# A change to a kernel

A Trainium2 kernel in Tile for eight cores. Each change is traced through the code before it is run; then its result is given, and at the end why.

## The inputs

From the reference program:

~~~python
kernel_name = 'mk_flamingo_gated_d1_seqx_r4_7b8cae'
~~~

The reference program's inputs, by name, type and shape, before any split over the cores:

~~~text
x: bfloat16 [4, 512, 512]
ctx_1024: bfloat16 [4, 512, 256]
g_xattn: bfloat16 [1]
g_ffn: bfloat16 [1]
L0_xattn_Wq: bfloat16 [128, 256]
L0_xattn_bq: bfloat16 [128]
L0_xattn_Wk: bfloat16 [128, 256]
L0_xattn_bk: bfloat16 [128]
L0_ffn_weight: bfloat16 [512, 512]
L0_ffn_gamma: bfloat16 [512]
L0_ffn_beta: bfloat16 [512]
L0_ffn_ln_weight: bfloat16 [512]
L0_ffn_ln_bias: bfloat16 [512]
~~~

## The kernel

This version passes the check below.

~~~python
from contextlib import ExitStack
import concourse.bass as bass
from concourse import mybir
from concourse.kernels.custom_comms.operand import get_peer_info
from concourse.libnrt import PhysicalAddress
from concourse.replica_groups import logical_to_physical_core_id
F32 = mybir.dt.float32
BF = mybir.dt.bfloat16
ACT = mybir.ActivationFunctionType
ALU = mybir.AluOpType
AX = mybir.AxisListType
ET = mybir.EngineType
P = 128
SMALL = 132
EPS = 1e-5
def input_shard_spec():
    return {
        "x": (("core_a", "core_b"), "hbm", None),
        "ctx_1024": (("core_a", "core_b"), None, None),
        "L0_ffn_weight": (("core_b", "hbm"), None),
        "L0_ffn_gamma": (("core_b", "hbm"),),
    }
def bits(m):
    return bin(m).count("1")
def four(mask, k):
    assert mask == 0xFFFF
    return 0xF << (4 * k)
class Arm:
    def __init__(self, arm):
        self.r = arm.logical % 8
        self.h = self.r % 2
        base = arm.logical - self.r
        self.pas = [PhysicalAddress.from_phys(logical_to_physical_core_id(base + q)) for q in range(8)]
        self.pa = arm.pa
    def to(self, q):
        return get_peer_info(self.pa, self.pas[q])
    def mask(self, src, dst):
        return get_peer_info(self.pas[src], self.pas[dst]).peer_dma_mask
def kernel(tc, ins, outs):
    nc = tc.nc
    x = ins["x"][0]
    ctx = ins["ctx_1024"][0]
    out = outs[0]
    with ExitStack() as es:
        sb = es.enter_context(tc.sbuf_pool(name="sb", bufs=1))
        ps = es.enter_context(tc.psum_pool(name="ps", bufs=1))
        es.enter_context(tc.manual_schedule())
        def pst(tag, shape=None, dt=F32):
            return ps.tile(shape or [P, 512], dt, name=tag, tag=tag, bufs=4 if tag == "pp" else 1)
        def t(shape, dt, name):
            return sb.tile(shape, dt, name=name)
        ctx_sb = t([P, 4, 256], BF, "ctx_sb")
        wq_sb = t([P, 256], BF, "wq_sb")
        wk_sb = t([P, 256], BF, "wk_sb")
        x_sb = t([P, 2, 512], BF, "x_sb")
        w_sb = t([P, 512], BF, "w_sb")
        bq_sb = t([P, 1], BF, "bq_sb")
        gam = t([P, 1], BF, "gam")
        lnr = t([12, P], BF, "lnr")
        lnw = t([P, 256], BF, "lnw")
        crow = t([P, 512], BF, "crow")
        g2 = t([P, 2], BF, "g2")
        nc.scalar.preload_act_table(ACT.Exp)
        zero = t([P, 512], BF, "zero")
        nc.vector.memset(zero[:], 0.0)
        nc.vector.memset(crow[:], 0.0)
        ident = t([P, P], BF, "ident")
        nc.gpsimd.memset(ident[:], 0.0)
        nc.gpsimd.dma_start(out=wk_sb[:], in_=ins["L0_xattn_Wk"][:, :])
        nc.gpsimd.dma_start(out=bq_sb[:], in_=ins["L0_xattn_bq"][:].rearrange("(p o) -> p o", o=1))
        nc.gpsimd.affine_select(
            out=ident[:], in_=ident[:], compare_op=ALU.not_equal, fill=1.0, base=0,
            pattern=[[-1, P]], channel_multiplier=1,
        )
        nc.gpsimd.dma_start(out=g2[:, 1:2], in_=ins["g_ffn"][:].partition_broadcast(P))
        nc.gpsimd.dma_start(out=gam[:], in_=ins["L0_ffn_gamma"][:].rearrange("(p o) -> p o", o=1))
        nc.gpsimd.dma_start(out=g2[:, 0:1], in_=ins["g_xattn"][:].partition_broadcast(P))
        for a in tc.SwitchCoreId([ET.SP], n=128):
            h = Arm(a).h
            hs = (h, 1 - h)
            def load_ctx(s):
                nc.sync.dma_start(
                    out=ctx_sb[:, 2 * s : 2 * s + 2],
                    in_=ctx[hs[s] * 256 : hs[s] * 256 + 256, :].rearrange("(j p) c -> p j c", p=P),
                )
            def load_x(i, s):
                nc.sync.dma_start(
                    out=x_sb[:, i, s * 256 : s * 256 + 256],
                    in_=x[i * P : (i + 1) * P, hs[s] * 256 : hs[s] * 256 + 256],
                )
            load_ctx(0)
            nc.sync.dma_start(out=wq_sb[:], in_=ins["L0_xattn_Wq"][:, :])
            load_ctx(1)
            nc.sync.dma_start(out=w_sb[:], in_=ins["L0_ffn_weight"][:, :])
            load_x(0, 0)
            load_x(0, 1)
            for k, nm in enumerate(("L0_ffn_ln_weight", "L0_ffn_ln_bias")):
                nc.sync.dma_start(out=lnr[4 * k : 4 * k + 4, :], in_=ins[nm][:].rearrange("(c p) -> c p", p=P))
            lnw_half = lambda s: ins["L0_ffn_ln_weight"][hs[s] * 256 : hs[s] * 256 + 256]
            for s in range(2):
                nc.sync.dma_start(
                    out=lnr[8 + 2 * s : 10 + 2 * s, :], in_=lnw_half(s).rearrange("(c p) -> c p", p=P)
                )
            load_x(1, 0)
            load_x(1, 1)
            nc.sync.dma_start(out=lnw[:], in_=lnw_half(1).partition_broadcast(P))
            for s in range(2):
                nc.sync.dma_start(
                    out=crow[2:3, s * 256 : s * 256 + 256],
                    in_=ins["L0_ffn_beta"][hs[s] * 256 : hs[s] * 256 + 256].rearrange("(o c) -> o c", o=1),
                )
        ones_b = t([P, P], BF, "ones_b")
        nc.vector.memset(ones_b[:], 1.0)
        mhalf = t([P, 1], F32, "mhalf")
        nc.vector.memset(mhalf[:], -0.5)
        z3 = t([P, P], BF, "z3")
        nc.vector.memset(z3[:], 0.0)
        dm3 = t([P, 2, P], BF, "dm3")
        nc.vector.memset(dm3[:], 0.0)
        slab = t([P, 512], BF, "slab")
        wmax = t([P, 1], BF, "wmax")
        small = t([2, SMALL], BF, "small")
        nc.vector.memset(small[:], 0.0)
        smr = t([2, 4, SMALL], BF, "smr")
        WT = t([P, 4, 512], BF, "WT")
        aown = [t([P, 4, P], BF, f"aown{i}") for i in range(2)]
        aoth = [t([P, 4, P], BF, f"aoth{i}") for i in range(2)]
        mine = [t([P, 512], BF, f"mine{i}") for i in range(2)]
        gath = [[t([P, 2, 512], BF, f"gath{i}_{k}") for k in range(4)] for i in range(2)]
        shared = [WT[:], smr[:], aoth[0][:], aoth[1][:]] + [gath[i][k][:] for i in range(2) for k in range(4)]
        cc = es.enter_context(tc.collective(replica_groups=[list(range(8))], shared_outs=shared, sems=19))
        sW, sM, sA, lS, sO = cc.sems[0], cc.sems[1], cc.sems[2:4], cc.sems[4], cc.sems[5:]
        def keep_warm(n, o):
            for _ in range(n):
                nc.tensor.matmul(o, lhsT=zero[:, :P], rhs=zero[:], start=True, stop=True)
        tg = t([P, 2], F32, "tg")
        xs = t([P, 2, 512], BF, "xs")
        xsT = [t([P, 4, P], BF, f"xsT{i}") for i in range(2)]
        st = t([P, 2, 2, 6], F32, "st")
        mv = t([P, 2, 2], F32, "mv")
        rs = t([P, 2], F32, "rs")
        nmean = t([P, 2], F32, "nmean")
        def power(o, var, eps):
            nc.gpsimd.tensor_scalar(out=o, in0=var, scalar1=1.0, scalar2=eps, op0=ALU.mult, op1=ALU.add)
            nc.gpsimd.tensor_tensor(out=o, in0=o, in1=mhalf[:], op=ALU.pow)
        def x_half(i, s):
            nc.vector.bn_stats(st[:, i, s], x_sb[:, i, s * 256 : s * 256 + 256])
        def x_mean(i):
            nc.vector.bn_aggr(mv[:, i], st[:, i])
        def x_rstd(i):
            power(rs[:, i : i + 1], mv[:, i, 1:2], EPS)
            nc.gpsimd.tensor_tensor(out=rs[:, i : i + 1], in0=rs[:, i : i + 1], in1=tg[:, 0:1], op=ALU.mult)
            nc.gpsimd.tensor_scalar(
                out=nmean[:, i : i + 1], in0=mv[:, i, 0:1], scalar1=-1.0, scalar2=0.0, op0=ALU.mult, op1=ALU.add
            )
        def x_scale(i):
            nc.vector.tensor_scalar(
                out=xs[:, i], in0=x_sb[:, i], scalar1=mv[:, i, 0:1], scalar2=rs[:, i : i + 1],
                op0=ALU.subtract, op1=ALU.mult,
            )
        def x_transpose(i, px):
            for c in range(4):
                nc.tensor.transpose(px[:, c, :], xs[:, i, c * P : (c + 1) * P], ident[:])
        def w_max():
            nc.vector.tensor_reduce(out=wmax[:], in_=w_sb[:], axis=AX.X, op=ALU.max, apply_absolute_value=True)
        ctxT = t([P, 2, 4, P], BF, "ctxT")
        def ctx_transposes(s):
            pc = pst("pp", [P, 2, 2, P], BF)
            for c in range(2):
                for j in range(2):
                    nc.tensor.transpose(pc[:, c, j, :], ctx_sb[:, 2 * s + j, c * P : (c + 1) * P], ident[:])
            return pc
        keep_warm(4, pst("mi")[:])
        pc = ctx_transposes(0)
        nc.vector.tensor_copy(ctxT[:, :, 0:2], pc[:])
        M = t([P, 2, 256], BF, "M")
        u = t([P, 2], F32, "u")
        pM = [pst("pp", [P, 256]), pst("pp", [P, 256])]
        for c in range(2):
            nc.tensor.matmul(pM[c][:], lhsT=wq_sb[:, c * P : (c + 1) * P], rhs=wk_sb[:], start=True, stop=True)
        nc.scalar.copy(M[:, 0], pM[0][:])
        nc.vector.tensor_copy(M[:, 1], pM[1][:])
        pc = ctx_transposes(1)
        nc.vector.tensor_copy(ctxT[:, :, 2:4], pc[:])
        pu = pst("mi", [P, 2])
        for c in range(2):
            nc.tensor.matmul(pu[:, c : c + 1], lhsT=wk_sb[:, c * P : (c + 1) * P], rhs=bq_sb[:], start=True, stop=True)
        nc.scalar.copy(u[:], pu[:])
        nc.scalar.activation(out=tg[:, 1:2], in_=g2[:, 1:2], func=ACT.Tanh)
        GT = t([P, 2, 256], BF, "GT")
        pG = [pst("pp", [P, 2, P]), pst("pp", [P, 2, P])]
        for k in range(2):
            for c in range(2):
                nc.tensor.matmul(
                    pG[k][:], lhsT=M[:, c, k * P : (k + 1) * P], rhs=ctxT[:, c, 0:2], start=c == 0, stop=c == 1
                )
        for k in range(2):
            nc.scalar.activation(
                out=GT[:, k], in_=pG[k][:].rearrange("c j p -> c (j p)"), func=ACT.Identity, bias=u[:, k : k + 1]
            )
        w_max()
        x_half(0, 0)
        x_half(0, 1)
        x_mean(0)
        p_sb = t([P, 2, 512], BF, "p_sb")
        nmax = t([P, 2], F32, "nmax")
        ssum = t([P, 2], F32, "ssum")
        rsum = t([P, 2], F32, "rsum")
        diag = t([P, 2, P], BF, "diag")
        pe = [pst("pp"), pst("pp")]
        def energies(i, c):
            nc.tensor.matmul(pe[i][:], lhsT=GT[:, c, i * P : (i + 1) * P], rhs=ctxT[:, c], start=c == 0, stop=c == 1)
        def row_max(i):
            nc.vector.tensor_reduce(out=nmax[:, i : i + 1], in_=pe[i][:], axis=AX.X, op=ALU.max, negate=True)
        def row_exp(i):
            nc.scalar.activation(
                out=p_sb[:, i, :], in_=pe[i][:], func=ACT.Exp, bias=nmax[:, i : i + 1], accum_out=ssum[:, i : i + 1]
            )
        def row_inv(i):
            nc.vector.reciprocal(rsum[:, i : i + 1], ssum[:, i : i + 1])
        def row_diag(i):
            nc.vector.tensor_scalar(
                out=diag[:, i, :], in0=ident[:], scalar1=rsum[:, i : i + 1], scalar2=None, op0=ALU.mult
            )
        def att_transpose(i, cs, pa):
            for c in cs:
                nc.tensor.matmul(
                    pa[:, c - cs[0], :], lhsT=p_sb[:, i, c * P : (c + 1) * P], rhs=diag[:, i], start=True, stop=True
                )
        sg = t([P, 512], BF, "sg")
        gs = t([P, 1], F32, "gs")
        gdiag = t([P, P], BF, "gdiag")
        nc.scalar.activation(out=sg[:], in_=w_sb[:], func=ACT.Sign)
        nc.scalar.activation(out=tg[:, 0:1], in_=g2[:, 0:1], func=ACT.Tanh)
        nc.gpsimd.tensor_tensor(out=gs[:], in0=gam[:], in1=tg[:, 1:2], op=ALU.mult)
        nc.gpsimd.tensor_scalar(
            out=gdiag[:], in0=ident[:], scalar1=gs[:, 0:1], scalar2=1.0, op0=ALU.mult, op1=ALU.mult
        )
        energies(0, 0)
        energies(1, 0)
        energies(0, 1)
        energies(1, 1)
        pf = pst("f1", [P, 4, P])
        for c in range(4):
            nc.tensor.matmul(pf[:, c, :], lhsT=sg[:, c * P : (c + 1) * P], rhs=gdiag[:], start=True, stop=True)
        pl = pst("mi", [P, 12], BF)
        nc.tensor.transpose(pl[:], lnr[:], ident[0:12, 0:12])
        pm = pst("f0", [1, P], BF)
        nc.tensor.transpose(pm[:], wmax[:], ident[:])
        nc.scalar.copy(slab[:], pf[:].rearrange("k c o -> k (c o)"))
        x_rstd(0)
        row_max(0)
        row_max(1)
        row_exp(0)
        row_exp(1)
        lncb = t([P, 2, 4], BF, "lncb")
        lnwc = t([P, 4], F32, "lnwc")
        nc.vector.tensor_copy(lncb[:].rearrange("p a c -> p (a c)"), pl[:, 0:8])
        nc.vector.tensor_reduce(out=small[0:1, P : P + 1], in_=pm[:], axis=AX.X, op=ALU.max)
        row_inv(0)
        nc.vector.tensor_copy(lnwc[:], pl[:, 8:12])
        row_diag(0)
        x_scale(0)
        pcs = pst("pt", [2, P])
        for c in range(4):
            nc.tensor.matmul(
                pcs[:], lhsT=lncb[:, :, c], rhs=slab[:, c * P : (c + 1) * P], start=c == 0, stop=c == 3
            )
        nc.scalar.copy(small[:, 0:P], pcs[:])
        def die_sends(m, pieces_for):
            tr = []
            for k in range(4):
                q = m.r // 4 * 4 + k
                i = m.to(q)
                j = m.r % 4
                pieces = pieces_for(
                    (j + 2 * (q % 2)) % 4, q % 2,
                    lambda ap, sem, i=i: bass.Dst(ap, rid=i.peer_routing_id, pnc=i.peer_pid, write_sem=sem.sem),
                )
                tr.append(bass.RemoteDMATransfer(dma_engine_mask=four(i.peer_dma_mask, (k + j) % 4), pieces=pieces))
            return tr
        def slab_pieces(j, odd, dst):
            if not odd:
                return [([slab[:]], [dst(WT[:, j], sW)])]
            return [
                ([slab[:, 0:256]], [dst(WT[:, j, 256:512], sW)]),
                ([slab[:, 256:512]], [dst(WT[:, j, 0:256], sW)]),
            ]
        def small_pieces(j, odd, dst):
            return [([small[:]], [dst(smr[:, j], sM)])]
        for a in tc.SwitchCoreId([ET.Pool], n=128):
            cc.remote_dma_fused(die_sends(Arm(a), slab_pieces), local_sem=lS)
        for a in tc.SwitchCoreId([ET.Pool], n=128):
            cc.remote_dma_fused(die_sends(Arm(a), small_pieces), local_sem=lS)
        row_inv(1)
        nc.vector.tensor_copy(z3[0:1, 2:3], tg[0:1, 1:2])
        row_diag(1)
        pa = pst("f1", [P, 4, P])
        att_transpose(0, range(4), pa)
        nc.scalar.copy(aown[0][:], pa[:])
        px = pst("f0", [P, 4, P], BF)
        x_transpose(0, px)
        nc.vector.tensor_copy(xsT[0][:], px[:])
        x1c = [t([P, 512], BF, f"x1c{i}") for i in range(2)]
        x1T = [t([P, 4, P], BF, f"x1T{i}") for i in range(2)]
        x1b = [t([P, 512], F32, f"x1b{i}") for i in range(2)]
        st2 = t([P, 2, 2, 6], F32, "st2")
        mv2 = t([P, 2, 2], F32, "mv2")
        r2 = t([P, 2], F32, "r2")
        dmr = t([P, 2, P], BF, "dmr")
        z3r = t([P, P], BF, "z3r")
        pp = [[None, None], [None, None]]
        pff = [None, None]
        def nch(c, k):
            return k if c < 2 else (k + 2) % 4
        def wchunk(c):
            return WT[:, :, c * P : (c + 1) * P]
        def flat(ap):
            return ap.rearrange("l c m -> l (c m)")
        def x1_start(i, s):
            pp[i][s] = pst("pp", [P, 2, P])
            nc.tensor.matmul(
                flat(pp[i][s][:]), lhsT=ident[:], rhs=x_sb[:, i, s * 256 : s * 256 + 256], start=True, stop=False
            )
        def x1_chunk(i, c):
            for k in range(4):
                nc.tensor.matmul(
                    pp[i][c // 2][:, c % 2], lhsT=xsT[i][:, k], rhs=att[c][:, nch(c, k)], start=False,
                    stop=c % 2 == 1 and k == 3,
                )
        def x1_centre(i, s):
            o, p = x1c[i][:, s * 256 : s * 256 + 256], flat(pp[i][s][:])
            if s == 0 or i == 1:
                nc.scalar.activation(out=o, in_=p, func=ACT.Identity, bias=nmean[:, i : i + 1])
            else:
                nc.vector.scalar_tensor_tensor(
                    out=o, in0=p, scalar=mv[:, i, 0:1], in1=lnw[:], op0=ALU.subtract, op1=ALU.mult
                )
        def x1_stats(i, s):
            nc.vector.bn_stats(st2[:, i, s], flat(pp[i][s][:]))
        def x1_transpose(i, s, tag):
            pt = pst(tag, [P, 2, P], BF)
            for c in range(2):
                m = s * 256 + c * P
                nc.tensor.transpose(pt[:, c], x1c[i][:, m : m + P], ident[:])
            return pt
        def x1T_copy(i, k, pt):
            w = lnwcs if i else lnwc
            nc.scalar.mul(x1T[i][:, k], pt[:, k % 2], w[:, k : k + 1])
        pa = [pst("pt", [P, 2, P]), pst("mi", [P, 2, P])]
        for g in range(2):
            att_transpose(1, range(2 * g, 2 * g + 2), pa[g])
        nc.scalar.copy(aown[1][:, 0:2], pa[0][:])
        nc.vector.tensor_copy(aown[1][:, 2:4], pa[1][:])
        for a in tc.SwitchCoreId([ET.Pool], n=128):
            m = Arm(a)
            i = m.to(m.r ^ 1)
            for s in range(2):
                cc.remote_dma(
                    aoth[s][:], aown[s][:], remote_sem=sA[s], pid=i.peer_pid, routing_id=i.peer_routing_id,
                    dma_engine_mask=i.peer_dma_mask, local_sem=lS,
                )
        att = aown + aoth
        def ffn_chunk(i, c, g=None):
            o, w = (pff[0], wchunk(c)) if g is None else (pff[1][g], wchunk(c)[:, 2 * g : 2 * g + 2])
            nc.tensor.matmul(o[:], lhsT=x1T[i][:, c], rhs=w, start=c == 0, stop=False)
        def stats(i):
            nc.vector.bn_aggr(mv2[:, i], st2[:, i])
            if i:
                nc.vector.tensor_scalar(
                    out=dm3[:, 1, 0:1], in0=mv[:, 1, 0:1], scalar1=mv2[:, 1, 0:1], scalar2=sc[:, 0:1],
                    op0=ALU.subtract, op1=ALU.mult,
                )
            else:
                nc.vector.tensor_tensor(out=dm3[:, 0, 0:1], in0=mv[:, 0, 0:1], in1=mv2[:, 0, 0:1], op=ALU.subtract)
            power(r2[:, i : i + 1], mv2[:, i, 1:2], EPS * EPS / (1 + EPS))
        def r2_scale(i):
            nc.gpsimd.tensor_tensor(out=r2[:, i : i + 1], in0=r2[:, i : i + 1], in1=sc[:], op=ALU.mult)
        def mean_row(i, tag):
            pd = pst(tag, [P, P])
            nc.tensor.matmul(pd[:], lhsT=dm3[:, i], rhs=ident[:], start=True, stop=True)
            nc.scalar.copy(dmr[:, i], pd[:])
        def residual(i, s):
            cols = slice(s * 256, s * 256 + 256)
            nc.vector.tensor_tensor(out=x1b[i][:, cols], in0=flat(pp[i][s][:]), in1=bias[:, cols], op=ALU.add)
        def part(i, g):
            o = (pff[0] if g is None else pff[1][g])[:].rearrange("l j o -> l (j o)")
            return o, slice(0, 512) if g is None else slice(g * 256, g * 256 + 256)
        def finish_mean(i, g=None):
            o, cols = part(i, g)
            nc.tensor.matmul(o, lhsT=dmr[:, i], rhs=crow[:, cols], start=False, stop=True)
        def finish(i, g=None):
            o, cols = part(i, g)
            nc.vector.scalar_tensor_tensor(
                out=mine[i][:, cols], in0=o, scalar=r2[:, i : i + 1], in1=x1b[i][:, cols], op0=ALU.mult, op1=ALU.add
            )
        ov = out.rearrange("b (h i p) m -> i p (b h) m", h=2, i=2)
        place = {2: (0, 0), 4: (0, 1), 3: (1, 0), 5: (1, 1), 1: (2, 0), 6: (2, 1), 7: (3, 0)}
        groups = [[(0, q, g) for q in qs for g in range(2)] for qs in ((1,), (2,), (4,), (5,), (6,), (3,), (7,))]
        groups += [[(1, q, g) for q in qs] for qs in ((2, 4), (3, 5)) for g in range(2)]
        groups += [[(1, q, g) for g in range(2)] for q in (1, 6, 7)]
        sem_of = {part: sO[k] for k, grp in enumerate(groups) for part in grp}
        def slot(i, q):
            k, j = place[q]
            return gath[i][k][:, j]
        def send(m, i, parts):
            n = m.to(0)
            cols = lambda s: slice(s[0] * 256, s[-1] * 256 + 256)
            pieces = []
            for own in parts:
                a = mine[i][:, cols(own)]
                b = slot(i, m.r)[:, cols([s ^ m.h for s in own])]
                sem = sem_of[i, m.r, own[0]].sem
                pieces.append(([a], [bass.Dst(b, rid=n.peer_routing_id, pnc=n.peer_pid, write_sem=sem)]))
            cc.remote_dma_fused(
                [bass.RemoteDMATransfer(dma_engine_mask=n.peer_dma_mask, pieces=pieces)], local_sem=lS
            )
        def send_first():
            for a in tc.SwitchCoreId([ET.Pool], n=128):
                m = Arm(a)
                if m.r:
                    send(m, 0, [(0,), (1,)] if m.h else [(0, 1)])
        def arrivals(m, i, qs, n=1, g=0, cols=slice(0, 512)):
            cc.wait_inc(
                sem_of[i, qs[0], g], n * sum(bits(m.mask(q, 0)) for q in qs), acquire=[slot(i, q)[:, cols] for q in qs]
            )
        def store_own(queue, i):
            queue.dma_start(out=ov[i, :, 0], in_=mine[i][:])
        def store(m, queue, i, q):
            arrivals(m, i, (q,), 1 + i)
            queue.dma_start(out=ov[i, :, q], in_=slot(i, q))
        def store_pair(m, queue, q, g):
            s = g ^ q % 2
            cols = slice(s * 256, s * 256 + 256)
            arrivals(m, 1, (q, q + 2), g=g, cols=cols)
            queue.dma_start(out=ov[1, :, q : q + 3 : 2, cols], in_=gath[1][place[q][0]][:, :, cols])
        def store_all(m):
            sp, act = nc.sync, nc.scalar
            store_own(sp, 0)
            for q in (1, 2, 4):
                store(m, sp, 0, q)
            for q in (5, 6, 3):
                store(m, act, 0, q)
            store(m, sp, 0, 7)
            store_own(nc.gpsimd, 1)
            store_pair(m, sp, 2, 0)
            store(m, act, 1, 1)
            store_pair(m, sp, 3, 0)
            store_pair(m, act, 2, 1)
            store(m, sp, 1, 6)
            store_pair(m, act, 3, 1)
            store(m, sp, 1, 7)
        def send_second():
            for a in tc.SwitchCoreId([ET.Pool, ET.SP, ET.Activation], n=128):
                m = Arm(a)
                sent = 64
                if m.r:
                    for g in range(2):
                        send(m, 1, [(g,)])
                    sent += 3 * bits(m.mask(m.r, 0))
                else:
                    store_all(m)
                cc.wait_inc(
                    lS, sent, acquire_for_writing=[slab[:], small[:], aown[0][:], aown[1][:]] + (
                        [mine[0][:], mine[1][:]] if m.r else []
                    ), block_collective=True,
                )
        cc.wait_inc(sW, 16, acquire=[WT[:]])
        cc.wait_inc(sA[0], 16, acquire=[aoth[0][:]])
        cc.wait_inc(sA[1], 16, acquire=[aoth[1][:]])
        cc.wait_inc(sM, 16, acquire=[smr[:]])
        x_half(1, 0)
        x_half(1, 1)
        nc.vector.tensor_reduce(out=z3[0:1, 1:2], in_=smr[0:1, :, P], axis=AX.X, op=ALU.max)
        nc.vector.tensor_copy(crow[0:2, :].rearrange("r (j o) -> r j o", j=4), smr[:, :, 0:P])
        x_mean(1)
        x_rstd(1)
        x1_start(0, 0)
        x1_chunk(0, 0)
        pff[0] = pst("f0", [P, 4, P])
        x1_start(0, 1)
        x1_chunk(0, 1)
        x1_start(1, 0)
        x1_start(1, 1)
        x1_centre(0, 0)
        x1_stats(0, 0)
        x1_chunk(0, 2)
        pz = pst("mi", [P, P + 1])
        nc.tensor.matmul(pz[:, 0:P], lhsT=z3[:], rhs=ones_b[:], start=True, stop=True)
        nc.tensor.matmul(pz[:, P : P + 1], lhsT=ones_b[:], rhs=z3[:, 1:2], start=True, stop=True)
        sc = t([P, 1], F32, "sc")
        nc.scalar.copy(z3r[:], pz[:, 0:P])
        nc.scalar.mul(sc[:], pz[:, P : P + 1], (1 + EPS) ** -0.5)
        lnwcs = t([P, 4], F32, "lnwcs")
        x1_chunk(0, 3)
        pt = x1_transpose(0, 0, "pt")
        x1T_copy(0, 0, pt)
        x1T_copy(0, 1, pt)
        bias = t([P, 512], F32, "bias")
        pb = pst("mi")
        nc.tensor.matmul(pb[:], lhsT=z3r[:], rhs=crow[:], start=True, stop=True)
        x1_centre(0, 1)
        pt = x1_transpose(0, 1, "f1")
        nc.scalar.copy(x1T[0][:, 2:4], pt[:])
        x1_stats(0, 1)
        x_scale(1)
        ffn_chunk(0, 0)
        ffn_chunk(0, 1)
        nc.scalar.copy(bias[:], pb[:])
        px = pst("pt", [P, 4, P], BF)
        x_transpose(1, px)
        stats(0)
        r2_scale(0)
        nc.gpsimd.tensor_scalar(
            out=lnwcs[:], in0=lnwc[:], scalar1=sc[:, 0:1], scalar2=1.0, op0=ALU.mult, op1=ALU.mult
        )
        nc.vector.tensor_copy(xsT[1][:], px[:])
        residual(0, 0)
        residual(0, 1)
        mean_row(0, "f1")
        ffn_chunk(0, 2)
        ffn_chunk(0, 3)
        finish_mean(0)
        x1_chunk(1, 0)
        x1_chunk(1, 1)
        x1_centre(1, 0)
        finish(0)
        send_first()
        x1_stats(1, 0)
        x1_chunk(1, 2)
        x1_chunk(1, 3)
        pt = x1_transpose(1, 0, "pt")
        x1_centre(1, 1)
        x1T_copy(1, 0, pt)
        x1T_copy(1, 1, pt)
        x1_stats(1, 1)
        pff[1] = [pst("f1", [P, 2, P]), pst("f0", [P, 2, P])]
        pt = x1_transpose(1, 1, "mi")
        x1T_copy(1, 2, pt)
        x1T_copy(1, 3, pt)
        stats(1)
        residual(1, 0)
        residual(1, 1)
        for c in range(3):
            for g in range(2):
                ffn_chunk(1, c, g)
        mean_row(1, "pt")
        for g in range(2):
            ffn_chunk(1, 3, g)
        for g in range(2):
            finish_mean(1, g)
            finish(1, g)
        send_second()
~~~

## The check

Each version is built for the chip and then run in the instruction-level simulator with its race detector on. The run must end, and the outputs must be finite and agree with the reference within bounds. A version can fail by a data race, a semaphore race, a deadlock, NaN or inf, wrong values, a read of memory that it has not written, or a refusal by the build. The simulator fills memory that was never written with NaN and refuses most reads of bytes that still belong to an earlier tile. Tile gives a tile its slot at its first write; tiles of one tag take their slots in the order in which the code first writes them, while other ready work may be reordered; a deadlock over slots is found when the kernel is built.

## Change 1, to the kernel above

~~~diff
--- before.py
+++ after.py
@@ -56,7 +56,7 @@
         w_sb = t([P, 512], BF, "w_sb")
         bq_sb = t([P, 1], BF, "bq_sb")
         gam = t([P, 1], BF, "gam")
-        lnr = t([12, P], BF, "lnr")
+        lnr = t([24, P], BF, "lnr")
         lnw = t([P, 256], BF, "lnw")
         crow = t([P, 512], BF, "crow")
         g2 = t([P, 2], BF, "g2")
@@ -64,12 +64,13 @@
         zero = t([P, 512], BF, "zero")
         nc.vector.memset(zero[:], 0.0)
         nc.vector.memset(crow[:], 0.0)
-        ident = t([P, P], BF, "ident")
-        nc.gpsimd.memset(ident[:], 0.0)
+        identx = t([P, P + 1], BF, "identx")
+        ident = identx[:, 0:P]
+        nc.gpsimd.memset(ident, 0.0)
         nc.gpsimd.dma_start(out=wk_sb[:], in_=ins["L0_xattn_Wk"][:, :])
         nc.gpsimd.dma_start(out=bq_sb[:], in_=ins["L0_xattn_bq"][:].rearrange("(p o) -> p o", o=1))
         nc.gpsimd.affine_select(
-            out=ident[:], in_=ident[:], compare_op=ALU.not_equal, fill=1.0, base=0,
+            out=ident, in_=ident, compare_op=ALU.not_equal, fill=1.0, base=0,
             pattern=[[-1, P]], channel_multiplier=1,
         )
         nc.gpsimd.dma_start(out=g2[:, 1:2], in_=ins["g_ffn"][:].partition_broadcast(P))
@@ -94,37 +95,42 @@
             nc.sync.dma_start(out=w_sb[:], in_=ins["L0_ffn_weight"][:, :])
             load_x(0, 0)
             load_x(0, 1)
-            for k, nm in enumerate(("L0_ffn_ln_weight", "L0_ffn_ln_bias")):
-                nc.sync.dma_start(out=lnr[4 * k : 4 * k + 4, :], in_=ins[nm][:].rearrange("(c p) -> c p", p=P))
+            lw, lb = (ins[nm][:].rearrange("(c p) -> c p", p=P) for nm in ("L0_ffn_ln_weight", "L0_ffn_ln_bias"))
+            nc.sync.dma_start(
+                out=lnr[0:16, :].rearrange("(a c) p -> a c p", a=4),
+                in_=bass.AP(lw.tensor, lw.offset, [[0, 4], [P, 4], [1, P]]),
+            )
+            nc.sync.dma_start(out=lnr[16:20, :], in_=lb)
             lnw_half = lambda s: ins["L0_ffn_ln_weight"][hs[s] * 256 : hs[s] * 256 + 256]
             for s in range(2):
                 nc.sync.dma_start(
-                    out=lnr[8 + 2 * s : 10 + 2 * s, :], in_=lnw_half(s).rearrange("(c p) -> c p", p=P)
+                    out=lnr[20 + 2 * s : 22 + 2 * s, :], in_=lnw_half(s).rearrange("(c p) -> c p", p=P)
                 )
             load_x(1, 0)
             load_x(1, 1)
             nc.sync.dma_start(out=lnw[:], in_=lnw_half(1).partition_broadcast(P))
             for s in range(2):
                 nc.sync.dma_start(
-                    out=crow[2:3, s * 256 : s * 256 + 256],
+                    out=crow[5:6, s * 256 : s * 256 + 256],
                     in_=ins["L0_ffn_beta"][hs[s] * 256 : hs[s] * 256 + 256].rearrange("(o c) -> o c", o=1),
                 )
         ones_b = t([P, P], BF, "ones_b")
         nc.vector.memset(ones_b[:], 1.0)
+        nc.vector.memset(identx[:, P : P + 1], 1.0)
         mhalf = t([P, 1], F32, "mhalf")
         nc.vector.memset(mhalf[:], -0.5)
         z3 = t([P, P], BF, "z3")
         nc.vector.memset(z3[:], 0.0)
-        dm3 = t([P, 2, P], BF, "dm3")
-        nc.vector.memset(dm3[:], 0.0)
+        asum = t([P, 4, P], BF, "asum")
+        nc.vector.memset(asum[:], 0.0)
         slab = t([P, 512], BF, "slab")
         wmax = t([P, 1], BF, "wmax")
-        small = t([2, SMALL], BF, "small")
+        small = t([5, SMALL], BF, "small")
         nc.vector.memset(small[:], 0.0)
-        smr = t([2, 4, SMALL], BF, "smr")
+        smr = t([5, 4, SMALL], BF, "smr")
         WT = t([P, 4, 512], BF, "WT")
-        aown = [t([P, 4, P], BF, f"aown{i}") for i in range(2)]
-        aoth = [t([P, 4, P], BF, f"aoth{i}") for i in range(2)]
+        aown = [t([P, 4 * P + 8 * i], BF, f"aown{i}") for i in range(2)]
+        aoth = [t([P, 4 * P + 8 * i], BF, f"aoth{i}") for i in range(2)]
         mine = [t([P, 512], BF, f"mine{i}") for i in range(2)]
         gath = [[t([P, 2, 512], BF, f"gath{i}_{k}") for k in range(4)] for i in range(2)]
         shared = [WT[:], smr[:], aoth[0][:], aoth[1][:]] + [gath[i][k][:] for i in range(2) for k in range(4)]
@@ -160,7 +166,7 @@
             )
         def x_transpose(i, px):
             for c in range(4):
-                nc.tensor.transpose(px[:, c, :], xs[:, i, c * P : (c + 1) * P], ident[:])
+                nc.tensor.transpose(px[:, c, :], xs[:, i, c * P : (c + 1) * P], ident)
         def w_max():
             nc.vector.tensor_reduce(out=wmax[:], in_=w_sb[:], axis=AX.X, op=ALU.max, apply_absolute_value=True)
         ctxT = t([P, 2, 4, P], BF, "ctxT")
@@ -168,7 +174,7 @@
             pc = pst("pp", [P, 2, 2, P], BF)
             for c in range(2):
                 for j in range(2):
-                    nc.tensor.transpose(pc[:, c, j, :], ctx_sb[:, 2 * s + j, c * P : (c + 1) * P], ident[:])
+                    nc.tensor.transpose(pc[:, c, j, :], ctx_sb[:, 2 * s + j, c * P : (c + 1) * P], ident)
             return pc
         keep_warm(4, pst("mi")[:])
         pc = ctx_transposes(0)
@@ -206,7 +212,7 @@
         nmax = t([P, 2], F32, "nmax")
         ssum = t([P, 2], F32, "ssum")
         rsum = t([P, 2], F32, "rsum")
-        diag = t([P, 2, P], BF, "diag")
+        diag = t([P, 2, P + 1], BF, "diag")
         pe = [pst("pp"), pst("pp")]
         def energies(i, c):
             nc.tensor.matmul(pe[i][:], lhsT=GT[:, c, i * P : (i + 1) * P], rhs=ctxT[:, c], start=c == 0, stop=c == 1)
@@ -220,12 +226,20 @@
             nc.vector.reciprocal(rsum[:, i : i + 1], ssum[:, i : i + 1])
         def row_diag(i):
             nc.vector.tensor_scalar(
-                out=diag[:, i, :], in0=ident[:], scalar1=rsum[:, i : i + 1], scalar2=None, op0=ALU.mult
+                out=diag[:, i, :], in0=identx[:], scalar1=rsum[:, i : i + 1], scalar2=None, op0=ALU.mult
             )
         def att_transpose(i, cs, pa):
-            for c in cs:
+            for k, c in enumerate(cs):
                 nc.tensor.matmul(
-                    pa[:, c - cs[0], :], lhsT=p_sb[:, i, c * P : (c + 1) * P], rhs=diag[:, i], start=True, stop=True
+                    pa[:, k * P : (k + 1) * P], lhsT=p_sb[:, i, c * P : (c + 1) * P], rhs=diag[:, i, 0:P],
+                    start=True, stop=True,
+                )
+        def att_sums(i, pa):
+            for c in range(4):
+                o = 2 * P + 4 * i + c
+                nc.tensor.matmul(
+                    pa[:, o : o + 1], lhsT=p_sb[:, i, c * P : (c + 1) * P], rhs=diag[:, i, P : P + 1],
+                    start=True, stop=True,
                 )
         sg = t([P, 512], BF, "sg")
         gs = t([P, 1], F32, "gs")
@@ -234,7 +248,7 @@
         nc.scalar.activation(out=tg[:, 0:1], in_=g2[:, 0:1], func=ACT.Tanh)
         nc.gpsimd.tensor_tensor(out=gs[:], in0=gam[:], in1=tg[:, 1:2], op=ALU.mult)
         nc.gpsimd.tensor_scalar(
-            out=gdiag[:], in0=ident[:], scalar1=gs[:, 0:1], scalar2=1.0, op0=ALU.mult, op1=ALU.mult
+            out=gdiag[:], in0=ident, scalar1=gs[:, 0:1], scalar2=1.0, op0=ALU.mult, op1=ALU.mult
         )
         energies(0, 0)
         energies(1, 0)
@@ -243,25 +257,25 @@
         pf = pst("f1", [P, 4, P])
         for c in range(4):
             nc.tensor.matmul(pf[:, c, :], lhsT=sg[:, c * P : (c + 1) * P], rhs=gdiag[:], start=True, stop=True)
-        pl = pst("mi", [P, 12], BF)
-        nc.tensor.transpose(pl[:], lnr[:], ident[0:12, 0:12])
+        pl = pst("mi", [P, 24], BF)
+        nc.tensor.transpose(pl[:], lnr[:], ident[0:24, 0:24])
         pm = pst("f0", [1, P], BF)
-        nc.tensor.transpose(pm[:], wmax[:], ident[:])
+        nc.tensor.transpose(pm[:], wmax[:], ident)
         nc.scalar.copy(slab[:], pf[:].rearrange("k c o -> k (c o)"))
         x_rstd(0)
         row_max(0)
         row_max(1)
         row_exp(0)
         row_exp(1)
-        lncb = t([P, 2, 4], BF, "lncb")
+        lncb = t([P, 5, 4], BF, "lncb")
         lnwc = t([P, 4], F32, "lnwc")
-        nc.vector.tensor_copy(lncb[:].rearrange("p a c -> p (a c)"), pl[:, 0:8])
+        nc.vector.tensor_copy(lncb[:].rearrange("p a c -> p (a c)"), pl[:, 0:20])
         nc.vector.tensor_reduce(out=small[0:1, P : P + 1], in_=pm[:], axis=AX.X, op=ALU.max)
         row_inv(0)
-        nc.vector.tensor_copy(lnwc[:], pl[:, 8:12])
+        nc.vector.tensor_copy(lnwc[:], pl[:, 20:24])
         row_diag(0)
         x_scale(0)
-        pcs = pst("pt", [2, P])
+        pcs = pst("pt", [5, P])
         for c in range(4):
             nc.tensor.matmul(
                 pcs[:], lhsT=lncb[:, :, c], rhs=slab[:, c * P : (c + 1) * P], start=c == 0, stop=c == 3
@@ -293,9 +307,9 @@
         for a in tc.SwitchCoreId([ET.Pool], n=128):
             cc.remote_dma_fused(die_sends(Arm(a), small_pieces), local_sem=lS)
         row_inv(1)
-        nc.vector.tensor_copy(z3[0:1, 2:3], tg[0:1, 1:2])
+        nc.vector.tensor_copy(z3[0:1, 5:6], tg[0:1, 1:2])
         row_diag(1)
-        pa = pst("f1", [P, 4, P])
+        pa = pst("f1")
         att_transpose(0, range(4), pa)
         nc.scalar.copy(aown[0][:], pa[:])
         px = pst("f0", [P, 4, P], BF)
@@ -311,8 +325,9 @@
         z3r = t([P, P], BF, "z3r")
         pp = [[None, None], [None, None]]
         pff = [None, None]
-        def nch(c, k):
-            return k if c < 2 else (k + 2) % 4
+        def att_chunk(c, k):
+            k = (k + (c >= 2) * 2 + c % 2 * 2) % 4
+            return att[c][:, k * P : (k + 1) * P]
         def wchunk(c):
             return WT[:, :, c * P : (c + 1) * P]
         def flat(ap):
@@ -320,12 +335,12 @@
         def x1_start(i, s):
             pp[i][s] = pst("pp", [P, 2, P])
             nc.tensor.matmul(
-                flat(pp[i][s][:]), lhsT=ident[:], rhs=x_sb[:, i, s * 256 : s * 256 + 256], start=True, stop=False
+                flat(pp[i][s][:]), lhsT=ident, rhs=x_sb[:, i, s * 256 : s * 256 + 256], start=True, stop=False
             )
         def x1_chunk(i, c):
             for k in range(4):
                 nc.tensor.matmul(
-                    pp[i][c // 2][:, c % 2], lhsT=xsT[i][:, k], rhs=att[c][:, nch(c, k)], start=False,
+                    pp[i][c // 2][:, c % 2], lhsT=xsT[i][:, k], rhs=att_chunk(c, k), start=False,
                     stop=c % 2 == 1 and k == 3,
                 )
         def x1_centre(i, s):
@@ -342,16 +357,18 @@
             pt = pst(tag, [P, 2, P], BF)
             for c in range(2):
                 m = s * 256 + c * P
-                nc.tensor.transpose(pt[:, c], x1c[i][:, m : m + P], ident[:])
+                nc.tensor.transpose(pt[:, c], x1c[i][:, m : m + P], ident)
             return pt
         def x1T_copy(i, k, pt):
             w = lnwcs if i else lnwc
             nc.scalar.mul(x1T[i][:, k], pt[:, k % 2], w[:, k : k + 1])
-        pa = [pst("pt", [P, 2, P]), pst("mi", [P, 2, P])]
-        for g in range(2):
-            att_transpose(1, range(2 * g, 2 * g + 2), pa[g])
-        nc.scalar.copy(aown[1][:, 0:2], pa[0][:])
-        nc.vector.tensor_copy(aown[1][:, 2:4], pa[1][:])
+        pa = [pst("pt", [P, 2 * P + 8]), pst("mi", [P, 2 * P])]
+        att_sums(0, pa[0])
+        att_transpose(1, (2, 3), pa[1])
+        att_sums(1, pa[0])
+        att_transpose(1, (0, 1), pa[0])
+        nc.vector.tensor_copy(aown[1][:, 0 : 2 * P], pa[1][:])
+        nc.scalar.copy(aown[1][:, 2 * P :], pa[0][:])
         for a in tc.SwitchCoreId([ET.Pool], n=128):
             m = Arm(a)
             i = m.to(m.r ^ 1)
@@ -366,20 +383,24 @@
             nc.tensor.matmul(o[:], lhsT=x1T[i][:, c], rhs=w, start=c == 0, stop=False)
         def stats(i):
             nc.vector.bn_aggr(mv2[:, i], st2[:, i])
-            if i:
-                nc.vector.tensor_scalar(
-                    out=dm3[:, 1, 0:1], in0=mv[:, 1, 0:1], scalar1=mv2[:, 1, 0:1], scalar2=sc[:, 0:1],
-                    op0=ALU.subtract, op1=ALU.mult,
-                )
-            else:
-                nc.vector.tensor_tensor(out=dm3[:, 0, 0:1], in0=mv[:, 0, 0:1], in1=mv2[:, 0, 0:1], op=ALU.subtract)
             power(r2[:, i : i + 1], mv2[:, i, 1:2], EPS * EPS / (1 + EPS))
         def r2_scale(i):
             nc.gpsimd.tensor_tensor(out=r2[:, i : i + 1], in0=r2[:, i : i + 1], in1=sc[:], op=ALU.mult)
-        def mean_row(i, tag):
+        def sums(k, c, src):
+            v = src[1][:, 4 * P :].rearrange("p (i c) -> p c i", i=2)
+            n = len(c)
+            nc.vector.tensor_scalar(
+                out=asum[:, c[0] : c[0] + n, 2 * k : 2 * k + 2], in0=v[:, (c[0] + 2 * k) % 4 : (c[0] + 2 * k) % 4 + n],
+                scalar1=-1 / 512, scalar2=None, op0=ALU.mult,
+            )
+        def mean_rows(i, tag):
             pd = pst(tag, [P, P])
-            nc.tensor.matmul(pd[:], lhsT=dm3[:, i], rhs=ident[:], start=True, stop=True)
-            nc.scalar.copy(dmr[:, i], pd[:])
+            for k in range(4):
+                nc.tensor.matmul(pd[:], lhsT=asum[:, k], rhs=xsT[i][:, k], start=k == 0, stop=k == 3)
+            if i:
+                nc.scalar.mul(dmr[:, i], pd[:], sc[:, 0:1])
+            else:
+                nc.scalar.copy(dmr[:, i], pd[:])
         def residual(i, s):
             cols = slice(s * 256, s * 256 + 256)
             nc.vector.tensor_tensor(out=x1b[i][:, cols], in0=flat(pp[i][s][:]), in1=bias[:, cols], op=ALU.add)
@@ -471,13 +492,15 @@
         cc.wait_inc(sM, 16, acquire=[smr[:]])
         x_half(1, 0)
         x_half(1, 1)
-        nc.vector.tensor_reduce(out=z3[0:1, 1:2], in_=smr[0:1, :, P], axis=AX.X, op=ALU.max)
-        nc.vector.tensor_copy(crow[0:2, :].rearrange("r (j o) -> r j o", j=4), smr[:, :, 0:P])
+        nc.vector.tensor_reduce(out=z3[0:1, 4:5], in_=smr[0:1, :, P], axis=AX.X, op=ALU.max)
+        nc.vector.tensor_copy(crow[0:5, :].rearrange("r (j o) -> r j o", j=4), smr[:, :, 0:P])
         x_mean(1)
+        sums(0, (0, 1, 2, 3), aown)
+        sums(1, (0, 1), aoth)
+        sums(1, (2, 3), aoth)
         x_rstd(1)
         x1_start(0, 0)
         x1_chunk(0, 0)
-        pff[0] = pst("f0", [P, 4, P])
         x1_start(0, 1)
         x1_chunk(0, 1)
         x1_start(1, 0)
@@ -487,7 +510,7 @@
         x1_chunk(0, 2)
         pz = pst("mi", [P, P + 1])
         nc.tensor.matmul(pz[:, 0:P], lhsT=z3[:], rhs=ones_b[:], start=True, stop=True)
-        nc.tensor.matmul(pz[:, P : P + 1], lhsT=ones_b[:], rhs=z3[:, 1:2], start=True, stop=True)
+        nc.tensor.matmul(pz[:, P : P + 1], lhsT=ones_b[:], rhs=z3[:, 4:5], start=True, stop=True)
         sc = t([P, 1], F32, "sc")
         nc.scalar.copy(z3r[:], pz[:, 0:P])
         nc.scalar.mul(sc[:], pz[:, P : P + 1], (1 + EPS) ** -0.5)
@@ -495,15 +518,17 @@
         x1_chunk(0, 3)
         pt = x1_transpose(0, 0, "pt")
         x1T_copy(0, 0, pt)
+        mean_rows(0, "f1")
         x1T_copy(0, 1, pt)
         bias = t([P, 512], F32, "bias")
         pb = pst("mi")
         nc.tensor.matmul(pb[:], lhsT=z3r[:], rhs=crow[:], start=True, stop=True)
         x1_centre(0, 1)
-        pt = x1_transpose(0, 1, "f1")
+        pt = x1_transpose(0, 1, "f0")
         nc.scalar.copy(x1T[0][:, 2:4], pt[:])
         x1_stats(0, 1)
         x_scale(1)
+        pff[0] = pst("f1", [P, 4, P])
         ffn_chunk(0, 0)
         ffn_chunk(0, 1)
         nc.scalar.copy(bias[:], pb[:])
@@ -517,7 +542,6 @@
         nc.vector.tensor_copy(xsT[1][:], px[:])
         residual(0, 0)
         residual(0, 1)
-        mean_row(0, "f1")
         ffn_chunk(0, 2)
         ffn_chunk(0, 3)
         finish_mean(0)
@@ -529,12 +553,13 @@
         x1_stats(1, 0)
         x1_chunk(1, 2)
         x1_chunk(1, 3)
+        x1_centre(1, 1)
+        mean_rows(1, "mi")
         pt = x1_transpose(1, 0, "pt")
-        x1_centre(1, 1)
         x1T_copy(1, 0, pt)
         x1T_copy(1, 1, pt)
         x1_stats(1, 1)
-        pff[1] = [pst("f1", [P, 2, P]), pst("f0", [P, 2, P])]
+        pff[1] = [pst("f0", [P, 2, P]), pst("f1", [P, 2, P])]
         pt = x1_transpose(1, 1, "mi")
         x1T_copy(1, 2, pt)
         x1T_copy(1, 3, pt)
@@ -544,7 +569,6 @@
         for c in range(3):
             for g in range(2):
                 ffn_chunk(1, c, g)
-        mean_row(1, "pt")
         for g in range(2):
             ffn_chunk(1, 3, g)
         for g in range(2):
~~~

### Trace

1. Hunks in order.
- `lnr` grows from 12 to 24 rows. `identx` is [P,129], with `ident` a view of it.
- The `ln_weight` load becomes one DMA that repeats four times into rows 0-15. Bias goes to rows 16-19, half weights to rows 20-23, beta to `crow` row 5.
- Column P of `identx` gets ones. `dm3` becomes `asum` [P,4,P].
- `small` and `smr` get 5 partitions. `aown[1]` and `aoth[1]` get 520 columns.
- `diag` gets 129 columns. `att_sums` is new, and `pl`, `lncb` and `pcs` are widened.
- The `z3` columns become 4 and 5. `att_chunk` replaces `nch`.
- `pa[0]` has 264 columns. `sums` and `mean_rows` replace `dm3` and `mean_row`.
- The tags "f0", "f1", "mi" and "pt" are reassigned, and `x1_centre(1, 1)` moves up.

2. Does `identx` have a writer for every byte? `nc.gpsimd.memset(ident, 0.0)` and `affine_select` write columns 0-127, and `nc.vector.memset(identx[:, P : P + 1], 1.0)` writes column 128. `row_diag` reads all 129 later in the code. `ident[0:24, 0:24]` slices a view. The fp32 scalar and bf16 streams are legal on VectorE. Column 128 of `diag` becomes 1/ssum.

3. Rows of `lnr`. The intended fill is row 4a+c = weight chunk c for a=0..3, then bias 16-19, then halves 20-21 and 22-23, which makes 24 rows. The source `[[0, 4], [P, 4], [1, P]]` reads 512 elements four times, in bounds. Repeating a source is allowed.

4. The destination is `lnr[0:16, :].rearrange("(a c) p -> a c p", a=4)`. With row length 128 its pattern is [512,4],[128,4],[1,128], so the second dim steps whole partitions. The Trainium skill's DMA page warns that an SBUF-side pattern of this sort builds and runs but takes the partition from dim 0 only on the chip. Read that way, only partitions 0, 4, 8 and 12 receive their rows, and the other data runs past the 256-byte row. Read flat, the two outer dims are mergeable: 4 steps of 4 rows containing 4 steps of one row are exactly rows 0-15. The result thus depends on whether the pattern is merged or read flat in build and simulator. No printed line settles that, so the point stays open as the main risk.

5. Given filled rows, `pl` is [P,24] bf16 with an even count. `pl[:, 0:20]` fills `lncb` [P,5,4], and `pl[:, 20:24]` fills `lnwc`. `pcs` has M=5, with rows 0-3 the weight sums and row 4 the bias sums. `small[:, 0:P]` receives five rows, and the maximum sits in row 0, column 128. The memset covers the remaining bytes of the 5x132 tile.

6. Small send. Each of four peers writes `smr[:, j]` on a four-engine mask, so 4x4 = 16 meets `cc.wait_inc(sM, 16, ...)`. The mask is unchanged. How five rows are divided over four engines is in unseen code; two rows were divided over four before. The `lS` count is 16+16+32 = 64, as before.

7. Attention layout. `att_transpose(1, (2, 3), pa[1])` puts chunks 2,3 at 0-255 of the mi tile. The pt tile holds chunks 0,1 at 0-255, sums of block 0 at 256-259 and of block 1 at 260-263. The copy `aown[1][:, 2 * P :]` is 520-256 = 264 columns, matching `pa[0][:]`. All 264 columns are written first. Its 1056 bytes fit one 2 KiB bank. Every matmul there has start and stop, so clearing the written-bits loses no open sum.

8. Is `att_chunk` right?
- c=0 gives k.
- c=1 gives k+2, matching the swapped storage.
- c=2 gives k+2, for the peer's reversed halves.
- c=3 gives k+4, which is k, both swaps cancelling.
For k=0 the positions are 0, 2, 2, 0; for k=3 they are 3, 1, 1, 3. All agree.

9. `sums`. The tail view is p, c, i. For the own source, `v[:, 0:4]` goes to `asum[:, 0:4, 0:2]`. For the peer, c=(0,1) reads v[2:4] and c=(2,3) reads v[0:2], into columns 2:4. Shapes agree. Peer reads follow `cc.wait_inc(sA[1], 16, acquire=[aoth[1][:]])`, and the acquire spans the tail.

10. Does `mean_rows` equal the removed `dm3` term? Each attention sum times -1/512, contracted with `xsT[i]` over four chunks, gives four partial values of -(mean(x1)-mean(x)). Formerly this was `mv` minus `mv2`. The four rows meet `crow` rows 0-3, all weight sums, so `finish_mean` adds them. `asum` columns 4-127 are zero from the memset, so `crow` rows 4,5 contribute nothing. For i=1, `nc.scalar.mul(dmr[:, i], pd[:], sc[:, 0:1])` retains the scale. The bf16 steps act on a small correction.

11. Bias term. `z3` column 4 holds the maximum and column 5 the gate. `pz` turns them into rows 4 and 5, meeting the bias sums and beta. Rows 0-3 of `z3r` are zero. `z3[:, 4:5]` feeds `sc`. Consistent.

12. PSUM slots, one buffer each.
- "f1": pa, mean_rows(0) read by the `dmr` copy, `pff[0]` read by `finish(0)`, then `pff[1][1]`.
- "f0": px, then x1_transpose(0,1) read by the `x1T` copy, then `pff[1][0]`.
- "mi": pz, pb read by the `bias` copy, mean_rows(1) read before x1_transpose(1,1).
- "pt": pcs, pa[0], x1_transpose(0,0), px, x1_transpose(1,0).
Each last reader precedes the next first write in code, and none of those readers needs a later tile. No cycle appears.

13. The moved `x1_centre(1, 1)` follows `x1_chunk(1, 3)`, which closes its accumulation. `mean_rows(1, "mi")` follows the write of `xsT[1]` and the definition of `sc`. No wait left with the removed blocks: `dm3` was local, and `mv2` still feeds `power`.

14. Weighing. Arithmetic, layouts, counts and slots close. The riskiest new access is the rearranged SBUF destination in step 4. A refusal by the build, or unwritten rows reaching the transpose of `lnr[:]`, would be the first failure if the pattern is not taken flat. Its flat meaning covers rows 0-15 exactly once, and `nc.tensor.transpose(pl[:], lnr[:], ident[0:24, 0:24])` then reads only written rows. The forecast leans to a pass in the simulator, with real doubt on that one DMA.

Verdict before the run: it passes the check (chance of passing: 62 in 100).

### Result

The version read memory that it had not written, or went out of bounds.

~~~text
concourse.bass_interp.WorkerFailure: Worker process crashed during simulation: 1 (exit code 1), 2 (exit code 1), 3 (exit code 1), 4 (exit code 1), 5 (exit code 1), 6 (exit code 1), 7 (exit code 1), 8 (exit code 1)
Worker 1 raised ValueError: lnr_109: access pattern [[512, 4], [1, 512]] at element offset 0, with 2-byte elements, spans bytes [0, 1024) of each partition, counted from the tensor's first byte there, but the tensor's bytes there are [0, 256). On trn2 a run past the end does not wrap into the next partition: it lands on whatever is allocated after the tensor in the same one. Keep the access inside the tensor, or allocate one tensor that covers the whole range
(The other workers' errors are in this exception's `raised`, and on stderr.)
~~~

## Trying a fix

Step 4 found this: on `lnr`, `[[512, 4], [1, 512]]` is its `[512,4],[128,4],[1,128]` with the inner dims merged, so bytes [0, 1024) against [0, 256). A repair can fill rows 0-15 with partitions in dim 0 alone; one DMA per copy does.

~~~diff
--- before.py
+++ after.py
@@ -97,8 +97,6 @@
             load_x(0, 1)
             lw, lb = (ins[nm][:].rearrange("(c p) -> c p", p=P) for nm in ("L0_ffn_ln_weight", "L0_ffn_ln_bias"))
-            nc.sync.dma_start(
-                out=lnr[0:16, :].rearrange("(a c) p -> a c p", a=4),
-                in_=bass.AP(lw.tensor, lw.offset, [[0, 4], [P, 4], [1, P]]),
-            )
+            for k in range(4):
+                nc.sync.dma_start(out=lnr[4 * k : 4 * k + 4, :], in_=lw)
             nc.sync.dma_start(out=lnr[16:20, :], in_=lb)
             lnw_half = lambda s: ins["L0_ffn_ln_weight"][hs[s] * 256 : hs[s] * 256 + 256]
~~~

Each load now writes four whole rows of `lnr` at 4k, with 256 bytes per partition, so nothing runs past the row, and rows 0-15 hold four copies of the weight before the transpose reads 24 rows. The source form is that of the old loads. Three more DMAs on the SP queue are the only addition. The first fault may have hidden another: the five-row small send over four engines, or the new PSUM order. Both counted out in the trace, so a pass is likely. Chance of passing: 84 in 100.

The patched version passed the check.

The run confirms that plain row blocks of `lnr` close the fault and that no second one was hidden from this check; the patched version was not run on a chip. The patch cures the fault and keeps the whole change except the single DMA, which becomes four. The forecast's "Both counted out in the trace" is false for the small send: step 6 found its count of 16, but left the split of five rows to unseen code.

## Why change 1 failed

The deciding rule is in the message and in the Trainium skill's DMA page: the partition comes from dim 0 only, and later steps stay within that partition's row. Before the change, each load wrote a plain block such as `lnr[4 * k : 4 * k + 4, :]`, whose dim 0 steps one row. A chip would be harmed: by the skill page the data past each row's 256 bytes lands in unrelated SBUF bytes of the same partitions, and twelve of the sixteen rows stay unwritten (not run).

The trace in hindsight. Step 4 computed the right pattern and cited the right rule, including the run past the 256-byte row, then left the point open because "the two outer dims are mergeable". Step 14 forecast a pass on that flat meaning. No printed line supports counting on that merge; the pair that the message shows merged is the inner one.

Step 14 also named a build refusal or unwritten rows reaching the transpose as the first failure if the pattern is not taken flat. The check fired before that transpose, on the range of the DMA's own destination. Step 3's row plan describes the intent, not what the DMA addresses; the patched version carries that plan out with four loads. Steps 5 to 13 concern code that the patched version keeps unchanged, and its pass showed no second fault there.

To carry over. When a change makes an SBUF side of a DMA through a rearrange that splits the partition dim, or through a hand-built pattern, write out the pattern, take partitions from dim 0 alone, and compare the byte range that the later dims span, from the pattern's start in the row, with the tensor's bytes per partition. A destination walked through a DGE shape register is exempt from the rule on later partition steps. Do not count on outer dims being merged back.
